# A change to a kernel

A Trainium2 kernel in raw Bass for eight cores. Each change is traced through the code before it is run; then its result is given, and at the end why.

## The inputs

From the reference program:

~~~python
kernel_name = 'mk_recurrent_d1_jaxref_2048_a84446'
def setup_inputs(seed: int = 0):
    np.random.seed(seed)
    _w = jnp.asarray
    def _L0_attn_setup():
        import math
        import jax, jax.numpy as jnp
        import numpy as np
        HID = 2048
        H = 16
        HKV = 8
        D = HID // H
        F = D
        SEQ = 2048
        BATCH = 2
        THETA = 10000.0
        def _rotate_half(x):
            x1, x2 = (x[..., :x.shape[-1] // 2], x[..., x.shape[-1] // 2:])
            return jnp.concatenate((-x2, x1), axis=-1)
        def _softmax_kernel(x, R):
            n = jnp.sqrt(jnp.sum(x * x, axis=-1, keepdims=True))
            x = x / jnp.maximum(n, 1e-06)
            p = jnp.einsum('...d,ed->...e', x, R)
            feats = jnp.concatenate([jnp.sin(p), jnp.cos(p)], axis=-1)
            return feats / math.sqrt(F)
        key = jax.random.key(seed)
        ks = jax.random.split(key, 10)
        s = lambda k, shape, scale=0.02: jax.random.normal(k, shape, dtype=jnp.float32) * scale
        return {'hidden_states': jax.random.normal(ks[0], (BATCH, SEQ, HID), dtype=jnp.float32), 'Wq': s(ks[1], (HID, HID)), 'bq': s(ks[2], (HID,)), 'Wk': s(ks[3], (HKV * D, HID)), 'bk': s(ks[4], (HKV * D,)), 'Wv': s(ks[5], (HKV * D, HID)), 'bv': s(ks[6], (HKV * D,)), 'Wo': s(ks[7], (HID, HID)), 'bo': s(ks[8], (HID,)), 'rand_matrix': jax.random.normal(ks[9], (F // 2, D), dtype=jnp.float32)}
    _L0_attn_in = _L0_attn_setup()
    def _L0_ffn_setup():
        import jax, jax.numpy as jnp
        import numpy as np
        K_TOP = 2
        key = jax.random.key(seed)
        ks = jax.random.split(key, 6)
        s = 0.02
        B, S, H, D = (4, 1024, 2048, 1024)
        E_SH, E_RT = (2, 16)
        return {'x': jax.random.normal(ks[0], (B, S, H), dtype=jnp.float32), 'Wsh_up': jax.random.normal(ks[1], (E_SH, H, D), dtype=jnp.float32) * s, 'Wsh_down': jax.random.normal(ks[2], (E_SH, D, H), dtype=jnp.float32) * s, 'Wrt_up': jax.random.normal(ks[3], (E_RT, H, D), dtype=jnp.float32) * s, 'Wrt_down': jax.random.normal(ks[4], (E_RT, D, H), dtype=jnp.float32) * s, 'W_router': jax.random.normal(ks[5], (H, E_RT), dtype=jnp.float32) * s}
    _L0_ffn_in = _L0_ffn_setup()
    _d = {
        "L0_attn_hidden_states": _L0_attn_in["hidden_states"],
        "L0_attn_Wq": _L0_attn_in["Wq"],
        "L0_attn_bq": _L0_attn_in["bq"],
        "L0_attn_Wk": _L0_attn_in["Wk"],
        "L0_attn_bk": _L0_attn_in["bk"],
        "L0_attn_Wv": _L0_attn_in["Wv"],
        "L0_attn_bv": _L0_attn_in["bv"],
        "L0_attn_Wo": _L0_attn_in["Wo"],
        "L0_attn_bo": _L0_attn_in["bo"],
        "L0_attn_rand_matrix": _L0_attn_in["rand_matrix"],
        "L0_ffn_Wsh_up": _L0_ffn_in["Wsh_up"],
        "L0_ffn_Wsh_down": _L0_ffn_in["Wsh_down"],
        "L0_ffn_Wrt_up": _L0_ffn_in["Wrt_up"],
        "L0_ffn_Wrt_down": _L0_ffn_in["Wrt_down"],
        "L0_ffn_W_router": _L0_ffn_in["W_router"],
    }
    _x0 = _d["L0_attn_hidden_states"]
    _d["L0_attn_hidden_states"] = jax.random.normal(jax.random.fold_in(jax.random.key(seed), 1), (2, 8192, 2048), dtype=_x0.dtype)
    del _x0
    return _d
~~~

## The kernel

This version passes the check below. Parts that the changes do not touch are left out, as marked.

~~~python
import math
from contextlib import ExitStack
import numpy as np
import ml_dtypes
import concourse.bass as bass
import concourse.mybir as mybir
from concourse.bass_utils import run_bass_kernel_spmd
F32 = mybir.dt.float32
I32 = mybir.dt.int32
BF16 = mybir.dt.bfloat16
AF = mybir.ActivationFunctionType
ALU = mybir.AluOpType
AX = mybir.AxisListType
NCORE = 8
HID = 2048
KCN = 16
H = 16
HKV = 8
NHEADS = H + HKV
DFF = 1024
DCN = 8
MCN = 16
NRT = 16
NSH = 2
NE = NSH + NRT
NBLK = 48
HALF = NBLK // 2
PER = 3
FAR = 65536.0
TWO_PI_IN = 6.283184
INV_2PI = 1.0 / 6.283185307179586
MAGIC = 12582912.0
MASKV = 2.0 / 128.0
def build_program(TC=2048):
    NG = TC // 128
    NT = 2 * NG
    ST = 512
    NST = TC // ST
    STG = ST // 16
    SGC = ST // 16
    NOC = H + HKV + HKV
    nc = bass.Bass("TRN2", target_bir_lowering=False)
    def din(n, s, d=F32):
        return nc.dram_tensor(n, s, d, kind="ExternalInput").ap()
    def scratch(n, s, d=BF16):
        return nc.dram_tensor(n, s, d, kind="Internal").ap()
    x_d = din("x", [TC, HID])
    xs_d = din("xs", [TC, HID])
# ... lines 49 to 57 left out
    bv_d = din("bv", [128, 8])
    bo_d = din("bo", [1, HID])
    cos_d = din("cosf", [128, TC])
    sin_d = din("sinf", [128, TC])
    mask_d = din("maskc", [128, 256], BF16)
    id_d = din("identc", [128, 128], BF16)
    pm_d = din("pmat", [128, 128], BF16)
    tri_d = din("tri", [128, 128], BF16)
    num_d = din("num", [128, 66])
    tok_d = din("tok", [128, 512], I32)
    offr_d = din("offr", [128, 1])
    offs_d = din("offs", [128, 1])
    out_d = nc.dram_tensor("out", [TC, HID], F32, kind="ExternalOutput").ap()
    xT_dram = scratch("xT_scr", [NT, 128, HID])
    xtm_dram = scratch("xtm_scr", [TC, HID])
    satt_dram = scratch("satt_scr", [H, NST, 128, ST])
    slot_dram = scratch("slot_scr", [NBLK * 128, 16], I32)
    ysh_dram = scratch("ysh_scr", [TC, HID], F32)
    y_dram = scratch("y_scr", [2 * TC, HID], F32)
    ctx = ExitStack()
    def sbuf(n, s, d, c=ctx):
        return c.enter_context(nc.sbuf_tensor(n, s, d))
    rt_sb = sbuf("rt_sb", [128, 128], BF16)
    wr_sb = sbuf("wr_sb", [128, 256], BF16)
    mask_sb = sbuf("mask_sb", [128, 256], BF16)
# ... lines 83 to 94 left out
    p1 = sbuf("p1", [128, 16], F32)
    p2 = sbuf("p2", [128, 16], F32)
# ... lines 97 to 147 left out
    after = sbuf("after", [128, 16], F32, c2)
# ... lines 149 to 153 left out
    slot[0] = sbuf("slot0", [128, 32768], BF16)
    c4 = ExitStack()
    slot[1] = sbuf("slot1", [128, 32768], BF16, c4)
    c3 = ExitStack()
    xT_sh = [sbuf(f"xT_sh{i}", [128, 8192], BF16, c3) for i in range(2)]
    hT_sh = sbuf("hT_sh", [128, 2 * 8 * 512], BF16, c3)
    y_sh = [sbuf(f"y_sh{i}", [128, HID], F32, c3) for i in range(2)]
    c3.close()
    xg = [sbuf(f"xg{i}", [128, HID], BF16, c4) for i in range(3)]
    xgT = [sbuf(f"xgT{i}", [128, HID], BF16, c4) for i in range(2)]
    hb = [sbuf(f"hb{i}", [128, DFF], BF16, c4) for i in range(2)]
    hT = [sbuf(f"hT{i}", [128, DFF], BF16, c4) for i in range(2)]
    y_b = [sbuf(f"y_b{i}", [128, HID], F32, c4) for i in range(2)]
    c4.close()
    bo_sb = sbuf("bo_sb", [128, HID], F32)
    y1_b = [sbuf(f"y1_b{i}", [128, HID], F32) for i in range(2)]
    y2_b = [sbuf(f"y2_b{i}", [128, HID], F32) for i in range(2)]
    ys_b = [sbuf(f"ys_b{i}", [128, HID], F32) for i in range(2)]
    xr_b = [sbuf(f"xr_b{i}", [128, HID], F32) for i in range(2)]
    at_b = [sbuf(f"at_b{i}", [128, HID], BF16) for i in range(2)]
    at_c = [sbuf(f"at_c{i}", [128, HID], BF16) for i in range(2)]
    sg_b = sbuf("sg_b", [128, HID], F32)
    s_b = sbuf("s_b", [128, HID], F32)
    o_b = [sbuf(f"o_b{i}", [128, HID], F32) for i in range(2)]
    pb = [ctx.enter_context(nc.psum_tensor(f"pb{i}", [128, 512], F32))
          for i in range(8)]
    pbh = [p.bitcast(BF16) for p in pb]
    def sem(n):
        return ctx.enter_context(nc.semaphore(n))
    d_const_sp, d_const_pool, s_set = sem("d_const_sp"), sem("d_const_pool"), sem("s_set")
    d_x = [sem(f"d_x{i}") for i in range(3)]
    d_xT = [sem(f"d_xT{i}") for i in range(2)]
    d_tm = [sem(f"d_tm{i}") for i in range(2)]
# ... lines 187 to 202 left out
    d_xsh = [sem(f"d_xsh{i}") for i in range(2)]
    p_shu, p_shd, a_shg, v_she, a_she = (sem("p_shu"), sem("p_shd"), sem("a_shg"),
                                         sem("v_she"), sem("a_she"))
    d_ysh = [sem(f"d_ysh{i}") for i in range(2)]
    d_xg = [sem(f"d_xg{i}") for i in range(3)]
    p_xT, v_xT, p_used, a_gelu = sem("p_xT"), sem("v_xT"), sem("p_used"), sem("a_gelu")
    p_hT, v_hT, v_y, a_y = sem("p_hT"), sem("v_hT"), sem("v_y"), sem("a_y")
    d_y = [sem(f"d_y{i}") for i in range(2)]
    d_wo = [sem(f"d_wo{i}") for i in range(4)]
    d_bo = sem("d_bo")
    d_y1 = [sem(f"d_y1{i}") for i in range(2)]
    d_y2 = [sem(f"d_y2{i}") for i in range(2)]
    d_ys = [sem(f"d_ys{i}") for i in range(2)]
    d_xr = [sem(f"d_xr{i}") for i in range(2)]
    d_at = [sem(f"d_at{i}") for i in range(2)]
    a_at = sem("a_at")
    p_wo, v_z, a_silu, v_s, v_o, d_out = (sem("p_wo"), sem("v_z"), sem("a_silu"),
                                          sem("v_s"), sem("v_o"), sem("d_out"))
    blk = ctx.enter_context(nc.Block())
    qkv_w = ([(wq_d, i) for i in range(16)] + [(wk_d, i) for i in range(8)]
             + [(wv_d, i) for i in range(8)])
    USE = 8
    def head_of(tensors, st, k):
        t = (tensors[0] if k < H else tensors[1])[st % 2]
        b = (k if k < H else k - H) * ST
        return t[:, b:b + ST]
    GH = 4
    NGH = NHEADS // GH
    def qkv_of(gi, i):
        if gi == NGH:
            return [NGH * 5 + i // 2] if i % 2 else []
        return [gi * 5 + i] + ([gi * 5 + 4] if i == GH - 1 else [])
    def slot_of(b):
        return 0 if b == 0 else 1 if b == NBLK - 1 else 1 - b % 2
    def nth_of(b):
        return (b + 1) // 2 if slot_of(b) == 0 else b // 2 - 1 + b % 2
    def before(b):
        return 0 if b == 1 else NBLK - 2 if b == NBLK - 1 else b - 2
    def list_at(b):
        return nth_of(b) + HALF * slot_of(b)
    def over_e(t):
        return bass.AP(t, 0, [[16, 128], [1, 16], [0, 16]])
    def over_g(t, w=16):
        return bass.AP(t, 0, [[w, 128], [0, 16], [1, 16]])
    def by_e(t):
        return bass.AP(t, 0, [[256, 128], [16, 16], [1, 16]])
    @blk.sync
    def sp_program(y):
        for dst, src in [(mask_sb, mask_d), (id_sb, id_d), (pm_sb, pm_d), (tri_sb, tri_d),
                         (num_sb, num_d), (tok_sb, tok_d),
                         (bq_sb, bq_d), (bk_sb, bk_d), (bv_sb, bv_d),
                         (offr_sb, offr_d), (offs_sb, offs_d)]:
            y.dma_start(out=dst[:], in_=src).then_inc(d_const_sp, 16)
        def ln_store(G):
            if G < NG:
                y.wait_ge(a_nrm, G + 1)
                y.dma_start(out=xtm_dram[G * 128:(G + 1) * 128, :],
                            in_=xn_tm[G % 2][:]).then_inc(d_tm[G % 2], 16)
            y.wait_ge(v_ev, G + 1)
            y.wait_ge(a_ev, G + 1)
            y.dma_start(out=xT_dram[G], in_=xT_st[G % 2][:]).then_inc(d_xT[G % 2], 16)
        for G in range(NT):
            src = xs_d if G < NG else x_d
            g = G % NG
            if G >= 3:
# ... lines 268 to 271 left out
            if G >= 2:
                ln_store(G - 2)
        ln_store(NT - 2)
        ln_store(NT - 1)
        y.wait_ge(s_set, 4)
        y.dma_start(out=bass.AP(slot_dram.tensor, 0, [[NBLK * 16, 128], [1, NBLK * 16]]),
                    in_=zero_sb[:]).then_inc(d_zero, 16)
        def att_store(st):
            y.wait_ge(a_av, (st + 1) * STG)
            dst = bass.AP(satt_dram.tensor, st * 128 * ST,
                          [[ST, 128], [NST * 128 * ST, H], [1, ST]])
            y.dma_start(out=dst, in_=attn_st[:]).then_inc(d_att, 16)
        y.wait_ge(d_xT[0], 16 * NG)
        y.wait_ge(d_xT[1], 16 * NG)
        for st in range(NST):
            if st >= 1:
                y.wait_ge(p_qkv, st * NOC)
            ap = bass.AP(xT_dram.tensor, (NG + st * 4) * 128 * HID,
                         [[HID, 128], [128 * HID, 4], [1, HID]])
            y.dma_start(out=xn_st[:], in_=ap).then_inc(d_xn_in, 16)
            if st >= 1:
                att_store(st - 1)
        att_store(NST - 1)
        y.wait_ge(d_slot, 16 * 32)
        y.dma_start(out=pair_i[:], in_=bass.AP(slot_dram.tensor, 0,
                                              [[16, 128], [128 * 16, NBLK], [1, 1]]),
                    allow_slow_non_contiguous=True).then_inc(d_tokix, 16)
        y.wait_ge(d_att, 16 * NST)
        y.wait_ge(p_av, NST * STG)
        def xsh_load(st):
            if st >= 2:
                y.wait_ge(p_shu, (st - 1) * 16)
            ap = bass.AP(xT_dram.tensor, st * 4 * 128 * HID,
                         [[HID, 128], [128 * HID, 4], [1, HID]])
            y.dma_start(out=xT_sh[st % 2][:], in_=ap).then_inc(d_xsh[st % 2], 16)
        xsh_load(0)
        xsh_load(1)
        for T in range(NG):
            if T % 4 == 0 and 2 <= T // 4 + 1 < NST:
                xsh_load(T // 4 + 1)
            y.wait_ge(v_she, (T + 1) * 2)
            y.wait_ge(a_she, (T + 1) * 2)
            y.dma_start(out=ysh_dram[T * 128:(T + 1) * 128, :],
                        in_=y_sh[T % 2][:]).then_inc(d_ysh[T % 2], 16)
        y.wait_ge(d_y[0], 16 * HALF)
        y.wait_ge(d_y[1], 16 * HALF)
        y.dma_start(out=bo_sb[:], in_=bass.AP(bo_d.tensor, 0, [[0, 128], [1, HID]])
                    ).then_inc(d_bo, 16)
        y.wait_ge(d_ysh[0], 16 * NG // 2)
        y.wait_ge(d_ysh[1], 16 * NG // 2)
        for h in range(H):
            rows = slice(h * 128, (h + 1) * 128)
            if h >= 2:
                y.wait_ge(v_z, 2 * (h - 1))
                y.wait_ge(v_o, 2 * (h - 1))
                y.wait_ge(a_at, h - 1)
            y.dma_start(out=ys_b[h % 2][:], in_=ysh_dram[rows, :]).then_inc(d_ys[h % 2], 16)
            y.dma_start(out=y1_b[h % 2][:], in_=y_dram[rows, :]).then_inc(d_y1[h % 2], 16)
            y.dma_start(out=y2_b[h % 2][:],
                        in_=y_dram[TC + h * 128:TC + (h + 1) * 128, :]).then_inc(d_y2[h % 2], 16)
            y.dma_start(out=xr_b[h % 2][:], in_=xs_d[rows, :]).then_inc(d_xr[h % 2], 16)
            ap = bass.AP(satt_dram.tensor, h * NST * 128 * ST,
                         [[ST, 128], [128 * ST, NST], [1, ST]])
            y.dma_start(out=at_b[h % 2][:], in_=ap).then_inc(d_at[h % 2], 16)
            if h >= 1:
                y.wait_ge(v_o, 2 * h)
                y.dma_start(out=out_d[(h - 1) * 128:h * 128, :],
                            in_=o_b[(h - 1) % 2][:]).then_inc(d_out, 16)
        y.wait_ge(v_o, 2 * H)
        y.dma_start(out=out_d[(H - 1) * 128:H * 128, :],
                    in_=o_b[(H - 1) % 2][:]).then_inc(d_out, 16)
        y.wait_ge(d_out, 16 * H)
    @blk.gpsimd
    def pool_program(g):
        for dst, src in [(wr_sb[:], wr_d), (rt_sb[:, 0:64], rt_d), (rt_sb[:, 64:128], rt_d),
                         (cos_sb[:], cos_d), (sin_sb[:], sin_d)]:
            g.dma_start(out=dst, in_=src).then_inc(d_const_pool, 16)
        g.memset(zero_sb[:], int(FAR)).then_inc(s_set, 1)
        last_row = g.to_reg(NE * 8 * 128 - 1)
        last_token = g.to_reg(TC - 1)
        last_pair = g.to_reg(2 * TC - 1)
        g.wait_ge(d_const_pool, 80)
        def w_load(st, j):
            J = st * NOC + j
            if j >= 3:
                g.wait_ge(p_qkv, J - 2)
            elif st >= 1:
                g.wait_ge(p_qkv, st * NOC)
            wt, oc = qkv_w[j]
            g.dma_start(out=wbuf[j % 3][:], in_=wt[oc]).then_inc(d_w[j % 3], 16)
        def rope_cos(st, k):
            n = st * NHEADS + k
            src = head_of((q_f, k_f), st, k)
            g.wait_ge(a_qkv, st * NOC + k + 1)
            if n >= 8:
                g.wait_ge(p_phi, n - 7)
            g.tensor_mul(sq_b[k % 8][:], src, src).then_inc(g_sq, 1)
            g.tensor_mul(qr_b[k % 8][:], src,
                         cos_sb[:, st * ST:(st + 1) * ST]).then_inc(g_cos, 1)
        for j in range(NOC):
            w_load(0, j)
        for st in range(NST):
# ... lines 374 to 407 left out
        def gather(b):
            if b >= 3:
                g.wait_ge(p_xT, 2 * (b - 2))
            q = list_at(b)
            g.indirect_dma_start(
                out=xg[b % 3][:], out_offset=None, in_=xtm_dram,
                in_offset=bass.IndirectOffsetOnAxis(ap=tokix[:, q:q + 1], axis=0),
                bounds_check=last_token, oob_is_err=False
            ).then_inc(d_xg[b % 3], 16)
        def y_store(b):
            g.wait_ge(v_y, (b + 1) * 2)
            g.wait_ge(a_y, (b + 1) * 2)
            q = list_at(b)
            g.indirect_dma_start(
                out=y_dram, in_=y_b[b % 2][:], in_offset=None,
                out_offset=bass.IndirectOffsetOnAxis(ap=pair_i[:, q:q + 1], axis=0),
                bounds_check=last_pair, oob_is_err=False
            ).then_inc(d_y[b % 2], 16)
        def ex_load(b, c):
            q = list_at(b)
            e = slot_of(b)
            if nth_of(b) >= 1:
                g.wait_ge(p_used, before(b) * USE + c + 1)
            elif c < 4:
                g.wait_ge(p_shu, ((NST - 1) * 2 + e) * 8 + 8)
            else:
                g.wait_ge(p_shd, (NG - 1) * 4 + c - 3)
            g.indirect_dma_start(
                out=slot[e][:, c * 4096:(c + 1) * 4096], out_offset=None,
# ... lines 437 to 455 left out
        for b in [1] + list(range(3, NBLK)):
            if b >= 3:
                y_store(b - 3)
            if b == NBLK - 1:
                gather(b)
                for c in range(4):
                    g.wait_ge(p_used, (NBLK - 3) * USE + 2 * c + 2)
                    g.dma_start(out=slot[0][:, c * 8192:(c + 1) * 8192],
                                in_=wo_d[c]).then_inc(d_wo[c], 16)
# ... lines 465 to 472 left out
    def pe_program(t):
        t.wait_ge(d_const_sp, 16 * 11)
        def logits(G):
            t.wait_ge(v_ev, G + 1)
            t.wait_ge(a_ev, G + 1)
            if G == 0:
                t.wait_ge(d_const_pool, 80)
            if G >= 2:
                t.wait_ge(v_lg, G - 1)
            for kc in range(KCN):
                mm = t.matmul(pb[4 + G % 2][:, 0:16], xT_st[G % 2][:, kc * 128:(kc + 1) * 128],
                              wr_sb[:, kc * 16:(kc + 1) * 16],
                              start=(kc == 0), stop=(kc == KCN - 1))
            mm.then_inc(p_lg, 1)
# ... lines 487 to 505 left out
        def qkv_mm(st, j):
            J = st * NOC + j
# ... lines 508 to 532 left out
        def norm_mm(st, k):
            n = st * NHEADS + k
            t.wait_ge(g_sq, n + 1)
            if k >= 2:
                t.wait_ge(a_ln, n - 1)
            elif st >= 1:
                t.wait_ge(v_vt, st * STG)
            t.matmul(pb[2 + k % 2][:, 0:ST], ones128[:], sq_b[k % 8][:],
                     start=True, stop=True).then_inc(p_nsq, 1)
        def rot_mm(st, k):
            n = st * NHEADS + k
            t.wait_ge(a_qkv, st * NOC + k + 1)
            if k >= 2:
                t.wait_ge(v_rsin, n - 1)
            elif st >= 1:
                t.wait_ge(v_mask, st * STG)
            t.matmul(pb[4 + k % 2][:, 0:ST], pm_sb[:], head_of((q_f, k_f), st, k),
                     start=True, stop=True).then_inc(p_pq, 1)
        for j in range(NOC):
            qkv_mm(0, j)
        for st in range(NST):
# ... lines 554 to 568 left out
            def av_mm(gg):
                m = st * STG + gg
                t.wait_ge(v_mask, m + 1)
                t.wait_ge(v_vt, m + 1)
                if gg >= 2:
                    t.wait_ge(a_av, m - 1)
                t.matmul(pb[6 + gg % 2][:, 0:256], v16_b[gg % 2][:], am_b[gg % 2][:],
                         start=True, stop=True).then_inc(p_av, 1)
# ... lines 577 to 594 left out
        def xpose(b):
            t.wait_ge(d_xg[b % 3], 16 * (b // 3 + 1))
            for hf in range(2):
                if b >= 1:
                    t.wait_ge(v_xT, 2 * (b - 1) + hf + 1)
                for c in range(8):
                    k = hf * 8 + c
                    tr = t.transpose(pbh[hf][:, c * 128:(c + 1) * 128],
                                     xg[b % 3][:, k * 128:(k + 1) * 128], id_sb[:])
                tr.then_inc(p_xT, 1)
        t.wait_ge(a_av, NST * STG)
        t.wait_ge(v_mask, NST * STG)
        for st in range(NST):
            t.wait_ge(d_xsh[st % 2], 16 * (st // 2 + 1))
            for e in range(2):
                for dc in range(DCN):
                    U = (st * 2 + e) * 8 + dc
# ... lines 612 to 625 left out
            for tt in range(4):
                T = st * 4 + tt
                for n in range(4):
                    if T >= 1:
                        t.wait_ge(v_she if n % 2 == 0 else a_she, (T - 1) * 2 + n // 2 + 1)
                    for e in range(2):
                        if T == 0:
                            t.wait_ge(d_ex[e][4 + n], 16)
                        for dc in range(DCN):
                            o = (e * 8 + dc) * 512 + tt * 128
                            w = 16384 + n * 4096 + dc * 512
                            mm = t.matmul(pb[4 + n][:, 0:512], hT_sh[:, o:o + 128],
                                          slot[e][:, w:w + 512],
                                          start=(e == 0 and dc == 0),
                                          stop=(e == 1 and dc == DCN - 1))
                    mm.then_inc(p_shd, 1)
        t.wait_ge(a_shg, NST * 16)
        t.wait_ge(v_she, NG * 2)
        t.wait_ge(a_she, NG * 2)
        for b in range(NBLK):
            e = slot_of(b)
            loaded = 16 * (nth_of(b) + 2)
            t.wait_ge(v_xT, 2 * (b + 1))
            if b >= 1:
                t.wait_ge(v_hT, 2 * b)
            for c in range(4):
                t.wait_ge(d_ex[e][c], loaded)
                for k in range(4):
                    kc = c * 4 + k
                    for hf in range(2):
                        o = kc * 1024 + hf * 512
                        mm = t.matmul(pb[2 + hf][:, 0:512], xgT[b % 2][:, kc * 128:(kc + 1) * 128],
                                      slot[e][:, o:o + 512],
                                      start=(kc == 0), stop=(kc == KCN - 1))
                mm.then_inc(p_used, 1)
            if b + 1 < NBLK:
                xpose(b + 1)
# ... lines 663 to 669 left out
            for n in range(4):
                t.wait_ge(d_ex[e][4 + n], loaded)
                if b >= 1:
                    t.wait_ge(v_y if n % 2 == 0 else a_y, (b - 1) * 2 + n // 2 + 1)
                for dc in range(DCN):
                    if n == 0 and dc % 4 == 0:
                        t.wait_ge(v_hT, 2 * b + dc // 4 + 1)
                    w = 16384 + n * 4096 + dc * 512
                    mm = t.matmul(pb[4 + n][:, 0:512], hT[b % 2][:, dc * 128:(dc + 1) * 128],
                                  slot[e][:, w:w + 512],
                                  start=(dc == 0), stop=(dc == DCN - 1))
                mm.then_inc(p_used, 1)
        t.wait_ge(v_y, NBLK * 2)
        t.wait_ge(a_y, NBLK * 2)
        t.wait_ge(v_hT, NBLK * 2)
        for h in range(H):
            t.wait_ge(a_at, h + 1)
            if h >= 2:
                t.wait_ge(v_s, 4 * (h - 1))
            for kc in range(KCN):
                if h == 0 and kc % 4 == 0:
                    t.wait_ge(d_wo[kc // 4], 16)
                for n in range(4):
                    w = kc * 2048 + n * 512
                    mm = t.matmul(pb[h % 2 * 4 + n][:, 0:512],
                                  at_c[h % 2][:, kc * 128:(kc + 1) * 128],
                                  slot[0][:, w:w + 512],
                                  start=(kc == 0), stop=(kc == KCN - 1))
            mm.then_inc(p_wo, 1)
    @blk.scalar
    def act_program(s):
        s.wait_ge(s_set, 4)
        for G in range(NT + 1):
            if G < NT:
# ... lines 704 to 706 left out
                s.activation(out=st_sd[G % 2][:], in_=st_mv[G % 2][:, 1:2], func=AF.Sqrt,
                             bias=eps_sb[:], scale=1.0).then_inc(a_sq, 1)
            if G >= 1:
                s.wait_ge(p_tr, 2 * (G - 1) + 2)
# ... lines 711 to 713 left out
                s.activation(out=xT_st[(G - 1) % 2][:, 1024:2048],
                             in_=pbh[(G - 1) % 2 * 2 + 1][:, 0:1024], func=AF.Copy,
                             bias=0.0, scale=1.0).then_inc(a_ev, 1)
            if G < NT:
                s.wait_ge(v_rs, 2 * G + 2)
# ... lines 719 to 721 left out
                s.activation(out=xn_tm[G % 2][:], in_=x_tm[G % 3][:], func=AF.Identity,
                             bias=st_nm[G % 2][:], scale=st_rs[G % 2][:]).then_inc(a_nrm, 1)
        s.wait_ge(r_dve, 2)
        s.activation(out=pr[:], in_=lg[:], func=AF.Exp).then_inc(a_exp, 1)
        s.wait_ge(d_const_sp, 16 * 11)
        def qkv_out(st, j):
# ... lines 728 to 739 left out
            s.activation(out=dst, in_=pb[j % 2][:, 0:ST], func=AF.Identity,
                         bias=bias, scale=1.0).then_inc(a_qkv, 1)
        def log_norm(st, k):
            n = st * NHEADS + k
            s.wait_ge(p_nsq, n + 1)
            if n >= 4:
                s.wait_ge(v_turn, n - 3)
            s.activation(out=rn_b[k % 4][:], in_=pb[2 + k % 2][:, 0:ST], func=AF.Ln,
                         bias=eps12_sb[:], scale=1.0).then_inc(a_ln, 1)
        def exp_norm(st, k):
            n = st * NHEADS + k
            s.wait_ge(a_ln, n + 1)
            s.activation(out=rn_b[k % 4][:], in_=rn_b[k % 4][:], func=AF.Exp,
                         scale=-0.5).then_inc(a_rn, 1)
        def sin(st, k):
            n = st * NHEADS + k
            s.wait_ge(v_arg, n + 1)
            if k < H:
                dst = bass.AP(fq, k * 16, [[STG * 256, 128], [256, STG], [1, 16]])
            else:
                dst = bass.AP(fk, (k - H) * 16, [[STG * 128, 128], [128, STG], [1, 16]])
            s.activation(out=dst, in_=rrA[k % 8][:], func=AF.Sin, bias=offs_sb[:],
                         scale=-TWO_PI_IN).then_inc(a_sin, 1)
        for j in range(NOC):
            qkv_out(0, j)
# ... lines 765 to 768 left out
        for st in range(NST):
# ... lines 770 to 789 left out
            for gg in range(STG):
                s.wait_ge(p_av, st * STG + gg + 1)
                s.activation(out=bass.AP(attn_st, gg * 16, [[H * ST, 128], [ST, H], [1, 16]]),
                             in_=pb[6 + gg % 2][:, 0:256], func=AF.Copy, bias=0.0,
                             scale=1.0).then_inc(a_av, 1)
        s.wait_ge(d_att, 16 * NST)
        for st in range(NST):
            for u in range(16):
                U = st * 16 + u
                s.wait_ge(p_shu, U + 1)
                if st >= 1:
                    s.wait_ge(p_shd, st * 16)
                s.activation(out=hT_sh[:, u * 512:(u + 1) * 512], in_=pb[U % 4][:, 0:512],
                             func=AF.Gelu).then_inc(a_shg, 1)
            for tt in range(4):
                T = st * 4 + tt
                if T >= 2:
                    s.wait_ge(d_ysh[T % 2], 16 * (T // 2))
                for n in (1, 3):
                    s.wait_ge(p_shd, T * 4 + n + 1)
                    s.activation(out=y_sh[T % 2][:, n * 512:(n + 1) * 512],
                                 in_=pb[4 + n][:, 0:512], func=AF.Copy, bias=0.0,
                                 scale=1.0).then_inc(a_she, 1)
        s.wait_ge(d_ysh[0], 16 * NG // 2)
        s.wait_ge(d_ysh[1], 16 * NG // 2)
        for b in range(NBLK):
            for hf in range(2):
                s.wait_ge(p_used, b * USE + 4)
                if b >= 2:
                    s.wait_ge(p_hT, 2 * (b - 1))
                s.activation(out=hb[b % 2][:, hf * 512:(hf + 1) * 512], in_=pb[2 + hf][:, 0:512],
                             func=AF.Gelu).then_inc(a_gelu, 1)
            for n in (1, 3):
                s.wait_ge(p_used, b * USE + 5 + n)
                if b >= 2:
                    s.wait_ge(d_y[b % 2], 16 * (b // 2))
                s.activation(out=y_b[b % 2][:, n * 512:(n + 1) * 512],
                             in_=pb[4 + n][:, 0:512], func=AF.Copy, bias=0.0,
                             scale=1.0).then_inc(a_y, 1)
        def at_copy(h):
            s.wait_ge(d_at[h % 2], 16 * (h // 2 + 1))
            if h >= 2:
                s.wait_ge(p_wo, h - 1)
            s.activation(out=at_c[h % 2][:],
                         in_=bass.AP(at_b[h % 2], 0, [[HID, 128], [1, 16], [ST, NST], [16, SGC]]),
                         func=AF.Copy, bias=0.0, scale=1.0).then_inc(a_at, 1)
        at_copy(0)
        for h in range(H):
            if h + 1 < H:
                at_copy(h + 1)
            s.wait_ge(v_z, 2 * (h + 1))
            if h >= 1:
                s.wait_ge(v_o, 2 * h - 1)
            s.activation(out=sg_b[:], in_=ys_b[h % 2][:], func=AF.Silu).then_inc(a_silu, 1)
    @blk.vector
    def dve_program(v):
        v.memset(ones128[:], 1.0).then_inc(s_set, 1)
        v.memset(eps_sb[:], 1e-5).then_inc(s_set, 1)
        v.memset(eps12_sb[:], 1e-12).then_inc(s_set, 1)
        for G in range(NT + 1):
            i = G % 2
            if G < NT:
                v.wait_ge(d_x[G % 3], 16 * (G // 3 + 1))
# ... lines 853 to 859 left out
            if G >= 1:
                P = G - 1
# ... lines 862 to 871 left out
            if G < NT:
# ... lines 873 to 877 left out
                v.scalar_tensor_tensor(st_nm[i][:], st_mv[i][:, 0:1], -1.0, st_rs[i][:],
                                       ALU.mult, ALU.mult).then_inc(v_rs, 1)
        v.wait_ge(d_const_sp, 16 * 11)
        ie_g = bass.AP(num_sb, 0, [[66, 128], [0, 16], [1, 16]])
# ... lines 882 to 889 left out
        v.wait_ge(r_dve, 4)
        v.tensor_tensor(by_e(pr), by_e(pr), over_e(mx), ALU.mult).then_inc(r_dve, 1)
        v.wait_ge(r_dve, 5)
        v.reduce_max(p1[:], by_e(pr), axis=AX.X).then_inc(r_dve, 1)
        v.wait_ge(r_dve, 6)
        v.tensor_tensor(by_e(eq), by_e(pr), over_e(p1), ALU.is_equal).then_inc(r_dve, 1)
        v.wait_ge(r_dve, 7)
        v.tensor_tensor(by_e(eq), by_e(eq), ie_g, ALU.mult).then_inc(r_dve, 1)
        v.wait_ge(r_dve, 8)
        v.tensor_reduce(ix[:], by_e(eq), AX.X, ALU.min).then_inc(r_dve, 1)
        v.wait_ge(r_dve, 9)
        v.tensor_tensor(by_e(m1), ie_g, over_e(ix), ALU.is_equal).then_inc(r_dve, 1)
        v.wait_ge(r_dve, 10)
        v.scalar_tensor_tensor(pr2[:], m1[:], -4.0, pr[:], ALU.mult, ALU.add).then_inc(r_dve, 1)
        v.wait_ge(r_dve, 11)
        v.reduce_max(p2[:], by_e(pr2), axis=AX.X).then_inc(r_dve, 1)
        v.wait_ge(r_dve, 12)
        v.tensor_tensor(by_e(eq), by_e(pr2), over_e(p2), ALU.is_equal).then_inc(r_dve, 1)
        v.wait_ge(r_dve, 13)
        v.tensor_tensor(by_e(eq), by_e(eq), ie_g, ALU.mult).then_inc(r_dve, 1)
        v.wait_ge(r_dve, 14)
        v.tensor_reduce(ix[:], by_e(eq), AX.X, ALU.min).then_inc(r_dve, 1)
# ... lines 912 to 921 left out
        R = 18 + NG
        v.wait_ge(r_dve, R)
        v.tensor_scalar(nb[:], cum[:, NG * 16:(NG + 1) * 16], 1.0 / 128.0, 0.49609375,
                        ALU.mult, ALU.add).then_inc(r_dve, 1)
        v.wait_ge(r_dve, R + 1)
        v.tensor_scalar(nb[:], nb[:], MAGIC, MAGIC, ALU.add, ALU.subtract).then_inc(r_dve, 1)
        v.wait_ge(r_dve, R + 2)
        v.tensor_copy(end[:, 0:1], nb[:, 0:1]).then_inc(r_dve, 1)
# ... lines 930 to 932 left out
        R = R + 18
        v.wait_ge(r_dve, R)
        v.tensor_sub(lim[:], end[:], nb[:]).then_inc(r_dve, 1)
        v.tensor_tensor(eq[:], pb[6][:, 0:256], cum[:, 0:256], ALU.add).then_inc(r_dve, 1)
        v.memset(first[:, 0:1], 0.0).then_inc(r_dve, 1)
        v.wait_ge(r_dve, R + 1)
        v.tensor_scalar(lim[:], lim[:], end[:, 15:16], float(NBLK), ALU.subtract,
                        ALU.add).then_inc(r_dve, 1)
        R = R + 4
        for e in range(1, 16):
# ... lines 943 to 947 left out
        R = R + 27
        v.wait_ge(r_dve, R + 3)
        v.tensor_scalar(nb[:], first[:], 128.0, None, ALU.mult).then_inc(r_dve, 1)
        R = R + 1
        v.wait_ge(r_dve, R + 3)
        v.tensor_tensor(by_e(eq), by_e(eq), over_g(nb), ALU.add).then_inc(r_dve, 1)
        v.wait_ge(r_dve, R + 4)
        v.tensor_mul(m1[:], m1[:], eq[:]).then_inc(r_dve, 1)
# ... lines 956 to 976 left out
        v.tensor_scalar(eb[:], eb[:], 1024.0, num_sb[:, 64:65], ALU.mult,
                        ALU.add).then_inc(r_dve, 1)
        v.wait_ge(r_dve, R + 14)
        v.scalar_tensor_tensor(eb[:], sk[:], FAR, eb[:], ALU.mult, ALU.add).then_inc(r_dve, 1)
        v.wait_ge(r_dve, R + 15)
        v.tensor_copy(widx_i[:], eb[:]).then_inc(v_idx, 1)
        v.wait_ge(d_const_pool, 80)
        for st in range(NST):
            for gi in range(NGH + 1):
                for i in range(GH):
# ... lines 987 to 993 left out
                    if gi >= 1:
# ... lines 995 to 998 left out
                        v.scalar_tensor_tensor(rrA[k2 % 8][:], pb[6 + k2 % 2][:, 0:ST], INV_2PI,
                                               rn_b[k2 % 4][:], ALU.mult,
                                               ALU.mult).then_inc(v_turn, 1)
                        v.wait_ge(v_turn, n2 + 1)
                        if n2 >= 2:
                            v.wait_ge(v_arg, n2 - 1)
                        v.tensor_scalar(kr_b[k2 % 2][:], rrA[k2 % 8][:], offr_sb[:], MAGIC,
                                        ALU.add, ALU.add).then_inc(v_round, 1)
                        v.wait_ge(v_round, n2 + 1)
                        v.scalar_tensor_tensor(rrA[k2 % 8][:], kr_b[k2 % 2][:], MAGIC,
# ... lines 1009 to 1017 left out
        def xT_out(b):
            for hf in range(2):
                v.wait_ge(p_xT, 2 * b + hf + 1)
                if b >= 2:
                    v.wait_ge(p_used, (b - 2) * USE + 4)
                v.tensor_copy(xgT[b % 2][:, hf * 1024:(hf + 1) * 1024],
                              pbh[hf][:, 0:1024]).then_inc(v_xT, 1)
        v.wait_ge(d_att, 16 * NST)
        for T in range(NG):
            if T == NG - 4:
# ... lines 1028 to 1030 left out
                v.tensor_scalar(half_f[:], pair_f[:], float(TC), float(-TC), ALU.is_ge,
                                ALU.mult).then_inc(v_pair, 1)
                v.wait_ge(v_pair, 2)
                v.tensor_add(pair_f[:], pair_f[:], half_f[:]).then_inc(v_pair, 1)
# ... lines 1035 to 1037 left out
            if T >= 2:
                v.wait_ge(d_ysh[T % 2], 16 * (T // 2))
            for n in (0, 2):
                v.wait_ge(p_shd, T * 4 + n + 1)
                v.tensor_copy(y_sh[T % 2][:, n * 512:(n + 1) * 512],
                              pb[4 + n][:, 0:512]).then_inc(v_she, 1)
        v.wait_ge(d_ysh[0], 16 * NG // 2)
        v.wait_ge(d_ysh[1], 16 * NG // 2)
        v.wait_ge(p_shd, NG * 4)
        for b in range(NBLK):
            for hf in range(2):
                v.wait_ge(p_hT, 2 * b + hf + 1)
                if b >= 2:
                    v.wait_ge(p_used, (b - 1) * USE)
                v.tensor_copy(hT[b % 2][:, hf * 512:(hf + 1) * 512],
                              pbh[2 + hf][:, 0:512]).then_inc(v_hT, 1)
            if b + 1 < NBLK:
                xT_out(b + 1)
            for n in (0, 2):
                v.wait_ge(p_used, b * USE + 5 + n)
                if b >= 2:
                    v.wait_ge(d_y[b % 2], 16 * (b // 2))
                v.tensor_copy(y_b[b % 2][:, n * 512:(n + 1) * 512],
                              pb[4 + n][:, 0:512]).then_inc(v_y, 1)
        v.wait_ge(d_bo, 16)
        for h in range(H):
            i = h % 2
            v.wait_ge(d_ys[i], 16 * (h // 2 + 1))
            v.wait_ge(d_y1[i], 16 * (h // 2 + 1))
            v.scalar_tensor_tensor(ys_b[i][:], y1_b[i][:], p1[:, h:h + 1], ys_b[i][:],
                                   ALU.mult, ALU.add).then_inc(v_z, 1)
            v.wait_ge(d_y2[i], 16 * (h // 2 + 1))
            v.wait_ge(v_z, 2 * h + 1)
            v.scalar_tensor_tensor(ys_b[i][:], y2_b[i][:], p2[:, h:h + 1], ys_b[i][:],
                                   ALU.mult, ALU.add).then_inc(v_z, 1)
            v.wait_ge(p_wo, h + 1)
            if h >= 1:
                v.wait_ge(v_o, 2 * h - 1)
            for n in range(4):
                c = slice(n * 512, (n + 1) * 512)
                v.tensor_add(s_b[:, c], pb[i * 4 + n][:, 0:512], bo_sb[:, c]).then_inc(v_s, 1)
            v.wait_ge(v_s, 4 * (h + 1))
            v.wait_ge(a_silu, h + 1)
            if h >= 2:
                v.wait_ge(d_out, 16 * (h - 1))
            v.tensor_mul(o_b[i][:], s_b[:], sg_b[:]).then_inc(v_o, 1)
            v.wait_ge(v_o, 2 * h + 1)
            v.wait_ge(d_xr[i], 16 * (h // 2 + 1))
            v.tensor_add(o_b[i][:], o_b[i][:], xr_b[i][:]).then_inc(v_o, 1)
    nc._kernel_ctx = ctx
    return nc
def _prep_tables(TC, core_id):
    t0 = core_id * TC
    idx = np.arange(t0, t0 + TC)
    pos = (idx % 8192).astype(np.float32)
    expo = (np.arange(0, 128, 2).astype(np.float32) / np.float32(128.0))
    inv_freq = (np.float32(1.0)
                / np.power(np.float32(10000.0), expo)).astype(np.float32)
    freqs = (pos[:, None] * inv_freq[None, :]).astype(np.float32)
    cos64 = np.cos(freqs).T.astype(np.float32)
    sin64 = np.sin(freqs).T.astype(np.float32)
    cosf = np.concatenate([cos64, cos64], axis=0)
    sinf = np.concatenate([sin64, sin64], axis=0)
    return np.ascontiguousarray(cosf), np.ascontiguousarray(sinf)
def _mask16():
    m = np.zeros((128, 256), dtype=np.float32)
    for t in range(16):
        for hk in range(8):
            for h in range(16):
                m[hk * 16 + t, h * 16 + t] = MASKV
    return m.astype(ml_dtypes.bfloat16)
def _pmat():
    p = np.zeros((128, 128), dtype=np.float32)
    for dp in range(64):
        p[dp + 64, dp] = -1.0
    for dp in range(64, 128):
        p[dp - 64, dp] = 1.0
    return p.astype(ml_dtypes.bfloat16)
def scram_rows(core, TC, quad):
    b, qc = core // quad, core % quad
    RPH = quad * TC // 16
    R = TC // 16
    h = np.arange(16)[:, None, None]
    r = np.arange(R)[None, None, :]
    idx = b * quad * TC + h * RPH + qc * R + r
    return idx.reshape(-1)
def host_prepare(inputs, TC=2048, ncores=NCORE, quad=None):
# ... lines 1125 to 1130 left out
    R = np.asarray(inputs["L0_attn_rand_matrix"])
# ... lines 1132 to 1184 left out
def kernel(**inputs):
    TC = 16384 // NCORE
    quad = 4
    in_maps = host_prepare(inputs, TC=TC, quad=quad)
    nc = build_program(TC=TC)
    res = run_bass_kernel_spmd(nc, in_maps, core_ids=list(range(NCORE)))
    out = np.empty((16384, HID), dtype=np.float32)
    for c in range(NCORE):
        out[scram_rows(c, TC, quad)] = res.results[c]["out"]
    return out.reshape(2, 8192, HID)
~~~

## The check

Each version is built for the chip and then run in the instruction-level simulator with its race detector on. The run must end, and the outputs must be finite and agree with the reference within bounds. A version can fail by a data race, a semaphore race, a deadlock, NaN or inf, wrong values, a read of memory that it has not written, or a refusal by the build. The simulator fills memory that was never written with NaN and refuses most reads of bytes that still belong to an earlier tile. The race detector takes semaphore waits and drains, with what follows from them, as order. Queue order serves between TensorE's matmuls and transposes, except in the row-tile case below; on another engine it does not order a compute instruction's write after an earlier compute instruction's read, whatever the distance. It also counts as data races, when nothing orders them, two engines on one PSUM bank and 32-partition quadrant, reads included; two matmuls from different row tiles of one tiling mode into one bank and quadrant; and two Pool instructions in which different Q7 cores both read or both write the same 16 partitions, the cores being counted from each operand's start partition. A wait on an engine's compute instruction covers its earlier compute instructions. Most reads of SBUF or PSUM bytes last written under another tensor's name are refused, padding included.

## Change 1, to the kernel above

~~~diff
--- before.py
+++ after.py
@@ -70,7 +70,7 @@
     out_d = nc.dram_tensor("out", [TC, HID], F32, kind="ExternalOutput").ap()
     xT_dram = scratch("xT_scr", [NT, 128, HID])
     xtm_dram = scratch("xtm_scr", [TC, HID])
-    satt_dram = scratch("satt_scr", [H, NST, 128, ST])
+    satt_dram = scratch("satt_scr", [H, 128, NST * ST])
     slot_dram = scratch("slot_scr", [NBLK * 128, 16], I32)
     ysh_dram = scratch("ysh_scr", [TC, HID], F32)
     y_dram = scratch("y_scr", [2 * TC, HID], F32)
@@ -164,17 +164,21 @@
     hb = [sbuf(f"hb{i}", [128, DFF], BF16, c4) for i in range(2)]
     hT = [sbuf(f"hT{i}", [128, DFF], BF16, c4) for i in range(2)]
     y_b = [sbuf(f"y_b{i}", [128, HID], F32, c4) for i in range(2)]
+    at_b = [sbuf(f"at_b{i}", [128, HID], BF16, c4) for i in range(3)]
+    bo_sb = sbuf("bo_sb", [128, HID], F32, c4)
+    xr_b = [sbuf("xr_b0", [128, HID], F32, c4)]
     c4.close()
-    bo_sb = sbuf("bo_sb", [128, HID], F32)
-    y1_b = [sbuf(f"y1_b{i}", [128, HID], F32) for i in range(2)]
-    y2_b = [sbuf(f"y2_b{i}", [128, HID], F32) for i in range(2)]
-    ys_b = [sbuf(f"ys_b{i}", [128, HID], F32) for i in range(2)]
-    xr_b = [sbuf(f"xr_b{i}", [128, HID], F32) for i in range(2)]
-    at_b = [sbuf(f"at_b{i}", [128, HID], BF16) for i in range(2)]
+    y1_b, y2_b, ys_b = [], [], []
+    for i in range(2):
+        y1_b.append(sbuf(f"y1_b{i}", [128, HID], F32))
+        y2_b.append(sbuf(f"y2_b{i}", [128, HID], F32))
+        ys_b.append(sbuf(f"ys_b{i}", [128, HID], F32))
+    y1_b.append(sbuf("y1_b2", [128, HID], F32))
+    y2_b.append(sbuf("y2_b2", [128, HID], F32))
     at_c = [sbuf(f"at_c{i}", [128, HID], BF16) for i in range(2)]
-    sg_b = sbuf("sg_b", [128, HID], F32)
-    s_b = sbuf("s_b", [128, HID], F32)
-    o_b = [sbuf(f"o_b{i}", [128, HID], F32) for i in range(2)]
+    ys_b.append(sbuf("ys_b2", [128, HID], F32))
+    s_b = [sbuf(f"s_b{i}", [128, HID], F32) for i in range(2)]
+    xr_b.append(sbuf("xr_b1", [128, HID], F32))
     pb = [ctx.enter_context(nc.psum_tensor(f"pb{i}", [128, 512], F32))
           for i in range(8)]
     pbh = [p.bitcast(BF16) for p in pb]
@@ -210,14 +214,15 @@
     d_y = [sem(f"d_y{i}") for i in range(2)]
     d_wo = [sem(f"d_wo{i}") for i in range(4)]
     d_bo = sem("d_bo")
-    d_y1 = [sem(f"d_y1{i}") for i in range(2)]
-    d_y2 = [sem(f"d_y2{i}") for i in range(2)]
-    d_ys = [sem(f"d_ys{i}") for i in range(2)]
+    d_y1 = [sem(f"d_y1{i}") for i in range(3)]
+    d_y2 = [sem(f"d_y2{i}") for i in range(3)]
+    d_ys = [sem(f"d_ys{i}") for i in range(3)]
     d_xr = [sem(f"d_xr{i}") for i in range(2)]
-    d_at = [sem(f"d_at{i}") for i in range(2)]
+    d_at = [sem(f"d_at{i}") for i in range(3)]
     a_at = sem("a_at")
-    p_wo, v_z, a_silu, v_s, v_o, d_out = (sem("p_wo"), sem("v_z"), sem("a_silu"),
-                                          sem("v_s"), sem("v_o"), sem("d_out"))
+    p_wo, v_z, a_silu, v_s, v_o = (sem("p_wo"), sem("v_z"), sem("a_silu"),
+                                   sem("v_s"), sem("v_o"))
+    d_out = [sem(f"d_out{i}") for i in range(2)]
     blk = ctx.enter_context(nc.Block())
     qkv_w = ([(wq_d, i) for i in range(16)] + [(wk_d, i) for i in range(8)]
              + [(wv_d, i) for i in range(8)])
@@ -278,8 +283,8 @@
                     in_=zero_sb[:]).then_inc(d_zero, 16)
         def att_store(st):
             y.wait_ge(a_av, (st + 1) * STG)
-            dst = bass.AP(satt_dram.tensor, st * 128 * ST,
-                          [[ST, 128], [NST * 128 * ST, H], [1, ST]])
+            dst = bass.AP(satt_dram.tensor, st * ST,
+                          [[NST * ST, 128], [NST * 128 * ST, H], [1, ST]])
             y.dma_start(out=dst, in_=attn_st[:]).then_inc(d_att, 16)
         y.wait_ge(d_xT[0], 16 * NG)
         y.wait_ge(d_xT[1], 16 * NG)
@@ -313,34 +318,58 @@
             y.wait_ge(a_she, (T + 1) * 2)
             y.dma_start(out=ysh_dram[T * 128:(T + 1) * 128, :],
                         in_=y_sh[T % 2][:]).then_inc(d_ysh[T % 2], 16)
+        def at_load(h):
+            if h >= 3:
+                y.wait_ge(a_at, h - 2)
+            y.dma_start(out=at_b[h % 3][:], in_=satt_dram[h]).then_inc(d_at[h % 3], 16)
+        def xr_load(h):
+            if h >= 2:
+                y.wait_ge(v_o, 2 * (h - 1))
+            y.dma_start(out=xr_b[h % 2][:],
+                        in_=xs_d[h * 128:(h + 1) * 128, :]).then_inc(d_xr[h % 2], 16)
+        def y_load(h):
+            if h >= 3:
+                y.wait_ge(v_z, 2 * (h - 2))
+            rows = slice(h * 128, (h + 1) * 128)
+            rows2 = slice(TC + h * 128, TC + (h + 1) * 128)
+            y.dma_start(out=y1_b[h % 3][:], in_=y_dram[rows, :]).then_inc(d_y1[h % 3], 16)
+            y.dma_start(out=y2_b[h % 3][:], in_=y_dram[rows2, :]).then_inc(d_y2[h % 3], 16)
+        def ys_load(h):
+            if h >= 3:
+                y.wait_ge(v_o, 2 * (h - 2) - 1)
+            y.dma_start(out=ys_b[h % 3][:],
+                        in_=ysh_dram[h * 128:(h + 1) * 128, :]).then_inc(d_ys[h % 3], 16)
+        y.wait_ge(p_shd, NG * 4)
+        y.wait_ge(d_ysh[0], 16 * NG // 2)
+        y.wait_ge(d_ysh[1], 16 * NG // 2)
+        for h in range(3):
+            at_load(h)
+        y.dma_start(out=bo_sb[:], in_=bass.AP(bo_d.tensor, 0, [[0, 128], [1, HID]])
+                    ).then_inc(d_bo, 16)
+        xr_load(0)
+        y.wait_ge(p_used, NBLK * USE)
+        ys_load(0)
+        ys_load(1)
         y.wait_ge(d_y[0], 16 * HALF)
         y.wait_ge(d_y[1], 16 * HALF)
-        y.dma_start(out=bo_sb[:], in_=bass.AP(bo_d.tensor, 0, [[0, 128], [1, HID]])
-                    ).then_inc(d_bo, 16)
-        y.wait_ge(d_ysh[0], 16 * NG // 2)
-        y.wait_ge(d_ysh[1], 16 * NG // 2)
+        y_load(0)
+        y_load(1)
+        xr_load(1)
+        ys_load(2)
+        y_load(2)
         for h in range(H):
-            rows = slice(h * 128, (h + 1) * 128)
-            if h >= 2:
-                y.wait_ge(v_z, 2 * (h - 1))
-                y.wait_ge(v_o, 2 * (h - 1))
-                y.wait_ge(a_at, h - 1)
-            y.dma_start(out=ys_b[h % 2][:], in_=ysh_dram[rows, :]).then_inc(d_ys[h % 2], 16)
-            y.dma_start(out=y1_b[h % 2][:], in_=y_dram[rows, :]).then_inc(d_y1[h % 2], 16)
-            y.dma_start(out=y2_b[h % 2][:],
-                        in_=y_dram[TC + h * 128:TC + (h + 1) * 128, :]).then_inc(d_y2[h % 2], 16)
-            y.dma_start(out=xr_b[h % 2][:], in_=xs_d[rows, :]).then_inc(d_xr[h % 2], 16)
-            ap = bass.AP(satt_dram.tensor, h * NST * 128 * ST,
-                         [[ST, 128], [128 * ST, NST], [1, ST]])
-            y.dma_start(out=at_b[h % 2][:], in_=ap).then_inc(d_at[h % 2], 16)
-            if h >= 1:
-                y.wait_ge(v_o, 2 * h)
-                y.dma_start(out=out_d[(h - 1) * 128:h * 128, :],
-                            in_=o_b[(h - 1) % 2][:]).then_inc(d_out, 16)
-        y.wait_ge(v_o, 2 * H)
-        y.dma_start(out=out_d[(H - 1) * 128:H * 128, :],
-                    in_=o_b[(H - 1) % 2][:]).then_inc(d_out, 16)
-        y.wait_ge(d_out, 16 * H)
+            if h + 3 < H:
+                at_load(h + 3)
+                y_load(h + 3)
+            y.wait_ge(v_o, 2 * (h + 1))
+            y.dma_start(out=out_d[h * 128:(h + 1) * 128, :],
+                        in_=s_b[h % 2][:]).then_inc(d_out[h % 2], 16)
+            if h + 3 < H:
+                ys_load(h + 3)
+            if h + 2 < H:
+                xr_load(h + 2)
+        y.wait_ge(d_out[0], 16 * H // 2)
+        y.wait_ge(d_out[1], 16 * H // 2)
     @blk.gpsimd
     def pool_program(g):
         for dst, src in [(wr_sb[:], wr_d), (rt_sb[:, 0:64], rt_d), (rt_sb[:, 64:128], rt_d),
@@ -679,11 +708,13 @@
                                   slot[e][:, w:w + 512],
                                   start=(dc == 0), stop=(dc == DCN - 1))
                 mm.then_inc(p_used, 1)
-        t.wait_ge(v_y, NBLK * 2)
-        t.wait_ge(a_y, NBLK * 2)
+        t.wait_ge(v_xT, NBLK * 2)
         t.wait_ge(v_hT, NBLK * 2)
         for h in range(H):
             t.wait_ge(a_at, h + 1)
+            if h == 1:
+                t.wait_ge(v_y, NBLK * 2)
+                t.wait_ge(a_y, NBLK * 2)
             if h >= 2:
                 t.wait_ge(v_s, 4 * (h - 1))
             for kc in range(KCN):
@@ -810,6 +841,13 @@
                     s.activation(out=y_sh[T % 2][:, n * 512:(n + 1) * 512],
                                  in_=pb[4 + n][:, 0:512], func=AF.Copy, bias=0.0,
                                  scale=1.0).then_inc(a_she, 1)
+        def at_copy(h):
+            s.wait_ge(d_at[h % 3], 16 * (h // 3 + 1))
+            if h >= 2:
+                s.wait_ge(p_wo, h - 1)
+            s.activation(out=at_c[h % 2][:],
+                         in_=bass.AP(at_b[h % 3], 0, [[HID, 128], [1, 16], [ST, NST], [16, SGC]]),
+                         func=AF.Copy, bias=0.0, scale=1.0).then_inc(a_at, 1)
         s.wait_ge(d_ysh[0], 16 * NG // 2)
         s.wait_ge(d_ysh[1], 16 * NG // 2)
         for b in range(NBLK):
@@ -819,6 +857,10 @@
                     s.wait_ge(p_hT, 2 * (b - 1))
                 s.activation(out=hb[b % 2][:, hf * 512:(hf + 1) * 512], in_=pb[2 + hf][:, 0:512],
                              func=AF.Gelu).then_inc(a_gelu, 1)
+            if b == NBLK - 1:
+                s.wait_ge(p_xT, 2 * NBLK)
+                at_copy(0)
+                at_copy(1)
             for n in (1, 3):
                 s.wait_ge(p_used, b * USE + 5 + n)
                 if b >= 2:
@@ -826,21 +868,11 @@
                 s.activation(out=y_b[b % 2][:, n * 512:(n + 1) * 512],
                              in_=pb[4 + n][:, 0:512], func=AF.Copy, bias=0.0,
                              scale=1.0).then_inc(a_y, 1)
-        def at_copy(h):
-            s.wait_ge(d_at[h % 2], 16 * (h // 2 + 1))
-            if h >= 2:
-                s.wait_ge(p_wo, h - 1)
-            s.activation(out=at_c[h % 2][:],
-                         in_=bass.AP(at_b[h % 2], 0, [[HID, 128], [1, 16], [ST, NST], [16, SGC]]),
-                         func=AF.Copy, bias=0.0, scale=1.0).then_inc(a_at, 1)
-        at_copy(0)
         for h in range(H):
-            if h + 1 < H:
-                at_copy(h + 1)
             s.wait_ge(v_z, 2 * (h + 1))
-            if h >= 1:
-                s.wait_ge(v_o, 2 * h - 1)
-            s.activation(out=sg_b[:], in_=ys_b[h % 2][:], func=AF.Silu).then_inc(a_silu, 1)
+            s.activation(out=ys_b[h % 3][:], in_=ys_b[h % 3][:], func=AF.Silu).then_inc(a_silu, 1)
+            if h + 2 < H:
+                at_copy(h + 2)
     @blk.vector
     def dve_program(v):
         v.memset(ones128[:], 1.0).then_inc(s_set, 1)
@@ -1059,31 +1091,34 @@
                     v.wait_ge(d_y[b % 2], 16 * (b // 2))
                 v.tensor_copy(y_b[b % 2][:, n * 512:(n + 1) * 512],
                               pb[4 + n][:, 0:512]).then_inc(v_y, 1)
+        def z_sum(h):
+            i = h % 3
+            v.wait_ge(d_ys[i], 16 * (h // 3 + 1))
+            v.wait_ge(d_y1[i], 16 * (h // 3 + 1))
+            v.scalar_tensor_tensor(ys_b[i][:], y1_b[i][:], p1[:, h:h + 1], ys_b[i][:],
+                                   ALU.mult, ALU.add).then_inc(v_z, 1)
+            v.wait_ge(d_y2[i], 16 * (h // 3 + 1))
+            v.wait_ge(v_z, 2 * h + 1)
+            v.scalar_tensor_tensor(ys_b[i][:], y2_b[i][:], p2[:, h:h + 1], ys_b[i][:],
+                                   ALU.mult, ALU.add).then_inc(v_z, 1)
+        z_sum(0)
         v.wait_ge(d_bo, 16)
         for h in range(H):
             i = h % 2
-            v.wait_ge(d_ys[i], 16 * (h // 2 + 1))
-            v.wait_ge(d_y1[i], 16 * (h // 2 + 1))
-            v.scalar_tensor_tensor(ys_b[i][:], y1_b[i][:], p1[:, h:h + 1], ys_b[i][:],
-                                   ALU.mult, ALU.add).then_inc(v_z, 1)
-            v.wait_ge(d_y2[i], 16 * (h // 2 + 1))
-            v.wait_ge(v_z, 2 * h + 1)
-            v.scalar_tensor_tensor(ys_b[i][:], y2_b[i][:], p2[:, h:h + 1], ys_b[i][:],
-                                   ALU.mult, ALU.add).then_inc(v_z, 1)
+            if h + 1 < H:
+                z_sum(h + 1)
             v.wait_ge(p_wo, h + 1)
-            if h >= 1:
-                v.wait_ge(v_o, 2 * h - 1)
+            if h >= 2:
+                v.wait_ge(d_out[i], 16 * (h // 2))
             for n in range(4):
                 c = slice(n * 512, (n + 1) * 512)
-                v.tensor_add(s_b[:, c], pb[i * 4 + n][:, 0:512], bo_sb[:, c]).then_inc(v_s, 1)
+                v.tensor_add(s_b[i][:, c], pb[i * 4 + n][:, 0:512], bo_sb[:, c]).then_inc(v_s, 1)
             v.wait_ge(v_s, 4 * (h + 1))
             v.wait_ge(a_silu, h + 1)
-            if h >= 2:
-                v.wait_ge(d_out, 16 * (h - 1))
-            v.tensor_mul(o_b[i][:], s_b[:], sg_b[:]).then_inc(v_o, 1)
+            v.tensor_mul(s_b[i][:], s_b[i][:], ys_b[h % 3][:]).then_inc(v_o, 1)
             v.wait_ge(v_o, 2 * h + 1)
             v.wait_ge(d_xr[i], 16 * (h // 2 + 1))
-            v.tensor_add(o_b[i][:], o_b[i][:], xr_b[i][:]).then_inc(v_o, 1)
+            v.tensor_add(s_b[i][:], s_b[i][:], xr_b[i][:]).then_inc(v_o, 1)
     nc._kernel_ctx = ctx
     return nc
 def _prep_tables(TC, core_id):
~~~

### Trace

1. The hunks, in order.
 - `satt_dram` becomes [H, 128, NST * ST].
 - `at_b` (3), `bo_sb` and `xr_b0` move into `c4`. After `c4.close()` come three each of `y1_b`/`y2_b`/`ys_b`, then `at_c`, two `s_b` and `xr_b1`. `sg_b` and `o_b` go away.
 - `d_y1`, `d_y2`, `d_ys` and `d_at` become three each, and `d_out` two.
 - `att_store` gets a new pattern.
 - SP's tail becomes `at_load`, `xr_load`, `y_load` and `ys_load` with early loads.
 - PE's output phase waits `v_xT` and `v_hT` first, and `v_y`/`a_y` only at h == 1.
 - ACT runs `at_copy(0)` and `at_copy(1)` inside block 47, and Silu works in place in `ys_b`.
 - DVE gets `z_sum`, one head ahead, and the result is formed in `s_b`.

2. Layout of satt. `att_store` writes at st*512 + p*2048 + h*262144 (4*128*512). That is element [h][p][st*512+c] of [16,128,2048]. `satt_dram[h]` gives each partition 2048 contiguous elements, st-major, which is the row the old load assembled. `at_copy` still reads `[ST, NST], [16, SGC]`. Values are unchanged.

3. Addresses in bytes from the end of `slot0`.
 - `c4`: slot1 0–65536; xg 65536–77824; xgT to 86016; hb to 90112; hT to 94208; y_b0 to 102400; y_b1 to 110592; at_b to 122880; bo_sb to 131072; xr_b0 to 139264.
 - `c3`: xT_sh 65536–98304; hT_sh to 114688; y_sh to 131072.
 - After the close: y1/y2/ys of 0 and 1 fill 0–49152, and y1_b2 and y2_b2 reach 65536. at_c0 lies on xg0 and at_c1 on xg1 (to 73728). ys_b2 73728–81920 lies on xg2 and xgT0. s_b0 to 90112 lies on xgT1 and hb. s_b1 to 98304 lies on hT and the first half of y_b0. xr_b1 to 106496 lies on y_b0 and y_b1.
 - Nothing after the close reaches 110592, so at_b, bo_sb and xr_b0 keep their names' bytes.

4. Does it fit? In the phases that hold slot0, the peak above the persistent tensors rises from 196608 to 204800 with slot0. The Trainium skill's SBUF page gives about 208 KiB usable, leaving about 8,000 bytes for persistent tensors in those phases. Their list is partly omitted: rt 256, wr 512, mask 512 and p1/p2 128 are printed, and `tok_sb` would be 2048 if it is persistent. The total cannot be formed, so this remains an open risk, not a finding.

5. Early loads. Before `at_load(0..2)`, bo and `xr_load(0)`, SP waits `p_shd` 64 and both `d_ysh` at 128. at_b0 covers the tail of hT_sh, whose last readers are the matmuls counted by `p_shd`; ACT's writes precede those through `a_shg`. at_b1, at_b2 and bo_sb cover y_sh, whose readers are the stores counted in `d_ysh`. xr_b0 lies beyond `c3`, on whatever phase-two tensors reached there. SP has by then waited `v_she`, `a_she`, `p_shd`, `d_att` and `d_slot`, covering earlier DVE, ACT and PE work. Pool's `tensor_mul` products are consumed by PE. Some declarations there are omitted. For satt itself, `y.wait_ge(d_att, 16 * NST)` comes earlier on SP.

6. Could `at_copy(0)` overwrite live xg? Block 45 used xg0, 46 used xg1 and 47 uses xg2. `s.wait_ge(p_xT, 2 * NBLK)` covers all transposes, and PE waited each gather's `d_xg` before them. xpose(47) is issued in PE's block 46, so ACT's wait in block 47 can be met. The `d_at` waits depend on no late ACT work.

7. Loads after the experts. `p_used` 384 frees slot1 for ys_b0 and ys_b1. ys_b0 is 16384–24576, inside slot1, whose last reader is block 47. Then `d_y` 384 on each parity (24 stores each) means every y_dram row has landed and y_b is free, so `y_load` and xr_b1 are ordered. Pool's stores followed `v_y` and `a_y`, so DVE's and ACT's writes are ordered too. ys_b2 covers xg2 and xgT0, both read only by PE before `p_used` 384.

8. PSUM at the turnover. h = 0 writes banks 0–3. `v_xT` 96 covers DVE's reads of banks 0 and 1, and `v_hT` 96 those of 2 and 3. Does Gelu's read of banks 2 and 3 remain open? Lines 663 to 669 are omitted, but `v_hT` is raised after `p_hT`, and PE reads hb there; the wait on `a_gelu` is not visible, and the change does not touch it. Banks 4–7 are still being read by block 47's copies during h = 0, but h = 1 waits `v_y` and `a_y` 96 first. From h = 2, `v_s` 4*(h-1) means the adds of h-2 are done.

9. First use of s_b. h = 0's adds follow `p_wo` 1, which covers PE's reads of xgT1 and hb. s_b1 at h = 1 touches y_b0. The question is whether store 46 is ordered before DVE: `z_sum(0)` waits `d_y1[0]`, and that load was issued after SP's `d_y` waits. Closed through the DMA chain.

10. Ring waits by hand.
 - `at_load(3)` needs `a_at` 1, so at_copy(0) has read at_b0.
 - `y_load(3)` needs `v_z` 2, so both sums of head 0 are done.
 - `ys_load(3)` needs `v_o` 1, the multiply that last reads ys_b0.
 - `xr_load(2)` needs `v_o` 2.
 - Middle trip, h = 7: `z_sum(8)` uses index 2 and waits 16*(8//3+1) = 48, the third load of that index (2, 5, 8).
 - Last, h = 15: index 0 had loads 0, 3, 6, 9, 12, 15, and its wait is 96.
 - s_b at h = 15 waits `d_out[1]` 112, seven stores (1 to 13). The final 16*H//2 = 128 is eight stores.

11. Semaphore ambiguity: each index's next load is issued only after a consumer that already waited for the previous count. For d_y2, the second sum raises `v_z` 2 after waiting for it; for d_out, store h+2 follows DVE's own wait. No two DMAs in flight share a count being waited on.

12. Removed waits. Silu no longer waits `v_o`, since sg_b is gone. It writes ys_b in place after `v_z` 2*(h+1), and the multiply waits `a_silu` h+1. The adds drop `v_o` 2h-1, replaced by `d_out[i]`, which follows `v_o` 2*(h-1), the end of the in-place chain on that s_b. Within a head, `v_s` 4*(h+1) and `v_o` 2h+1 separate the in-place steps.

13. Cycles? DVE at h needs `p_wo` h+1, which needs `a_at` h+1. at_copy(h) follows silu(h-2), which needs z_sum(h-2), run in DVE's trip h-3. z_sum(h+1) needs loads SP issues in its trip h-2, which at most wait `v_o` 2*(h-1), finished in DVE's trip h-2. `d_out` at trip h needs SP's trip h-2. at_load(h+3) needs at_copy(h), which needs only `p_wo` h-1 and loads already issued. No wait points forward. At the start, y_store(47) needs `a_y` 96, and ACT's copies wait on nothing in the output phase.

14. Operands: the DVE adds take one PSUM input. The new SBUF inputs start at partition 0, and Silu and `at_copy` run from SBUF to SBUF. All are legal.

15. Forecast. No ordering fault was found. The riskiest access is s_b1 and xr_b1 over y_b, closed by `y.wait_ge(d_y[0], 16 * HALF)` and its pair before `y_load(0)`. What remains is the unsummed SBUF growth of 8192 bytes in the phases that hold slot0. The version should pass.

Verdict before the run: it passes the check (chance of passing: 83 in 100).

### Result

The version passed the check.

## Why change 1 passed

A near version failed with a semaphore race:

~~~text
SemaphoreRace: SP (I-521) increments semaphore 218:d_out from 224 to 240 and is not ordered after DVE (I-22138)'s wait for it >= 224, which can be met by SP (I-517) (incremented it to 224) and also by this update: on hardware the wait may pass after either.
~~~

From that version to this one:

~~~diff
--- before.py
+++ after.py
@@ -221,6 +221,7 @@
     d_at = [sem(f"d_at{i}") for i in range(3)]
     a_at = sem("a_at")
-    p_wo, v_z, a_silu, v_s, v_o, d_out = (sem("p_wo"), sem("v_z"), sem("a_silu"),
-                                          sem("v_s"), sem("v_o"), sem("d_out"))
+    p_wo, v_z, a_silu, v_s, v_o = (sem("p_wo"), sem("v_z"), sem("a_silu"),
+                                   sem("v_s"), sem("v_o"))
+    d_out = [sem(f"d_out{i}") for i in range(2)]
     blk = ctx.enter_context(nc.Block())
     qkv_w = ([(wq_d, i) for i in range(16)] + [(wk_d, i) for i in range(8)]
@@ -363,10 +364,11 @@
             y.wait_ge(v_o, 2 * (h + 1))
             y.dma_start(out=out_d[h * 128:(h + 1) * 128, :],
-                        in_=s_b[h % 2][:]).then_inc(d_out, 16)
+                        in_=s_b[h % 2][:]).then_inc(d_out[h % 2], 16)
             if h + 3 < H:
                 ys_load(h + 3)
             if h + 2 < H:
                 xr_load(h + 2)
-        y.wait_ge(d_out, 16 * H)
+        y.wait_ge(d_out[0], 16 * H // 2)
+        y.wait_ge(d_out[1], 16 * H // 2)
     @blk.gpsimd
     def pool_program(g):
@@ -1108,5 +1110,5 @@
             v.wait_ge(p_wo, h + 1)
             if h >= 2:
-                v.wait_ge(d_out, 16 * (h - 1))
+                v.wait_ge(d_out[i], 16 * (h // 2))
             for n in range(4):
                 c = slice(n * 512, (n + 1) * 512)
~~~

The place that could break is reuse of the two `s_b` buffers: `s_b[1]` for head 15 is rewritten while stores may still be in flight. `v.wait_ge(d_out[i], 16 * (h // 2))` waits for 112 on `d_out[1]`, the seven odd stores 1 to 13. The next increment of that semaphore, store 15, follows `y.wait_ge(v_o, 2 * (h + 1))`, which comes after DVE's own wait.

The near version counted all stores on one `d_out`. At h = 15 it waited for 16*14 = 224. Store 14 needs only `v_o` 30, raised before that wait, so its increments to 240 may stand in for missing ones of store 13. The message names exactly this: 224 by I-517, 240 by I-521. The Trainium skill's DMA page gives the same rule for two DMAs in flight on one semaphore.

Why only h = 15 is reported is likely this: earlier, `z_sum(h + 1)` waits for `ys_load(h + 1)`, queued on SP behind store h-2; there is no `z_sum(16)`. The kernel before change 1 also had one `d_out`, but each head's sums first waited for that head's loads, queued behind store h-2. On the chip (not run), the adds could overwrite `s_b[1]` under store 13.

The trace in hindsight. The forecast was right. Step 11 decided it: "store h+2 follows DVE's own wait", with step 10's counts of 112 and 128, which recount correctly.

Step 13 is false where it says at_copy(h) "needs only `p_wo` h-1 and loads already issued". For h >= 2 it also follows silu(h-2) on ACT, which waits `v_z` 2*(h-1); the same step says so earlier. That sum runs in DVE's trip h-3, so no cycle results. The step's last sentence is loose too: block 47's `y_b` copies on ACT follow at_copy(0) and at_copy(1), which wait for `d_at`. Those loads are issued on SP before its `p_used` wait, so again no cycle results.

Step 1 lists all three `ys_b` before `at_c`; `ys_b2` is allocated after `at_c`, as step 3 places it.

The pass settles step 4's doubt: the 204800 bytes of the phases that hold slot0 fit beside the omitted persistent tensors. Steps 5 and 8 rested partly on left-out lines (the phase-two tensors under `xr_b0`, and the `a_gelu` wait); the run reported no race there.

To carry over. When a store-completion wait is moved earlier or buffers are reused two deep, check for each trip, the last included, whether the next store on the same semaphore can be in flight at the wait without being ordered after the completion of the stores that the wait counts; one semaphore per buffer removes the ambiguity if its next store follows the wait.
